# A change to a kernel

A Trainium2 kernel in raw Bass. Each change is traced through the code before it is run; then its result is given, and at the end why.

## The inputs

The reference program's inputs, by name, type and shape:

~~~text
L0_attn_hidden_states: float32 [2, 2048, 256]
L0_attn_wq: float32 [256, 1024]
L0_attn_wk: float32 [256, 1024]
L0_attn_wv: float32 [256, 1024]
L0_attn_wo: float32 [1024, 256]
L0_attn_rel_bias: float32 [32, 16]
L0_ffn_gate_w: float32 [8, 256]
L0_ffn_gate_b: float32 [8]
L0_ffn_expert_w: float32 [8, 256, 256]
L0_ffn_expert_b: float32 [8, 256]
~~~

## The kernel

This version passes the check below. Parts that the changes do not touch are left out, as marked.

~~~python
import numpy as np
import concourse.bass as bass
from concourse import mybir
from contextlib import ExitStack
B, S, D = 2, 2048, 256
H, DK = 16, 64
PAIRS = H // 2
NEG = -3.0e38
BUCKETS = 32
E = 8
KT = D // 128
TT = S // 128
QC = 512
CHUNKS = S // QC
QT = QC // 128
KC = S // 512
BAND = 3 * 128
EPS = 1e-5
# ... lines 19 to 25 left out
W_UNIT = 64.0
# ... lines 27 to 43 left out
YJ = QT // 2
RING = 8
SLOTS = B * CHUNKS
FILLS = 3 * 4
# ... lines 48 to 53 stand in the diff
WO_AT = 15
INV_UNIT = 512.0
SQ = 16
# ... lines 57 to 71 left out
def jobs_of(g):
    out = []
    for s, (kind, n) in sorted(JOBS.items()):
        if kind == "proj":
            if g % CHUNKS == CHUNKS - 1:
                continue
# ... lines 78 to 83 stand in the diff
    hot = (np.arange(BUCKETS)[:, None] == bucket[None, :]).astype(np.float32)
    onehot = np.zeros((BUCKETS, 2, 512), np.float32)
    onehot[:, 0, :511] = hot[:, ::-1]
# ... lines 87 to 101 left out
def layer(nc, x, w_pairs, wo, rel_bias, gate_wT, gate_b, expert_wT, expert_bT, onehot, rows, eye, out, w_scratch, t_scratch):
# ... lines 103 to 105 left out
    with ctx:
# ... lines 107 to 110 left out
        def sem(name):
            return ctx.enter_context(nc.semaphore(name))
        xh = sb("xh", [128, KT, B * S], f16)
        xl = sb("xl", [128, KT, B * S], f16)
# ... lines 115 to 118 left out
        tab = sb("tab", [128, 2, 9, 128], f32)
# ... lines 120 to 122 left out
        acc = [sb(f"acc{n}", [128, 2, QC], f32) for n in range(2)]
# ... lines 124 to 139 left out
        ident = sb("ident", [128, 128], f32)
# ... lines 141 to 152 left out
        mv = sb("mv", [128, TT, 2], f32)
# ... lines 154 to 157 left out
        psums = sb("psums", [128, KT, TT // 4], f32)
        pooled = sb("pooled", [128, KT], f32)
        gwT = sb("gwT", [128, KT, E], f32)
        eb = sb("eb", [128, FF], f32)
        g1 = sb("g1", [1, 8, E], f32)
        gate = sb("gate", [128, E], f32)
        qh, ql, kh, kl = [[qk[:, S * (2 * n + b):S * (2 * n + b + 1)] for b in range(B)] for n in range(4)]
        xr = qk[:, :].bitcast(f32).rearrange("p (t d) -> p t d", d=D)
        twin = ew16[:, 0, 0, :].bitcast(f32).rearrange("p (h n) -> p h n", h=2)
        kd = ew16[:, 0, 1, :].rearrange("p (b n k) -> p b n k", b=B, n=2)
        ewh, ewl = ew16[:, 0, :, :], ew16[:, 1, :, :]
        pflat = prob[:, :, :, :].rearrange("p r h q -> p (r h q)")
        ewf = pflat[:, 0:KT * FF * 128].rearrange("p (k n) -> p k n", k=KT)
        ge = prob[:, :, :, :].rearrange("p r h q -> p (r h) q")
# ... lines 172 to 178 stand in the diff
        pm = pb("pm", [128, 512], f32)
        consts_in = sem("consts_in")
        rel_in = sem("rel_in")
# ... lines 182 to 188 left out
        xr_in = [sem(f"xr_in{b}") for b in range(B)]
        ew_in = sem("ew_in")
        ew_hi = sem("ew_hi")
        ew_lo = sem("ew_lo")
# ... lines 193 to 233 left out
        y_add = sem("y_add")
        y_zero = sem("y_zero")
        lnv = sem("lnv")
        ln_add = sem("ln_add")
        ln_sq = sem("ln_sq")
        xn_ready = sem("xn_ready")
        tr_ready = sem("tr_ready")
        xh_a = sem("xh_a")
        xl_v = sem("xl_v")
        res = sem("res")
        gv = sem("gv")
        g_log = sem("g_log")
# ... lines 246 to 257 stand in the diff
        def step_of(n):
            g, s = divmod(n % STEPS, TT)
            return g, s, key_tiles(g % CHUNKS)[s]
# ... lines 261 to 269 left out
        def _(sp):
# ... lines 271 to 298 left out
            def inverse_in(G):
                sp.wait_ge(den_row, G + 1)
                for h in range(2):
                    sp.dma_start(den_c[32 * h:32 * h + 32, :], den_s[64 * h:64 * h + 1, :].rearrange("o (a b) -> o a b", b=SQ)).then_inc(den_in, 16)
                sp.wait_ge(inv_hi, G + 1)
                sp.wait_ge(inv_lo, G + 1)
                sp.wait_ge(inv_ready, G + 1)
                for n in range(2):
                    for h in range(2):
                        sp.dma_start(inv_r[2 * n + h:2 * n + h + 1, :].rearrange("o (a b) -> o a b", b=SQ),
                                     inv16[32 * h:32 * h + 32, n, :]).then_inc(inv_in, 16)
            max_in(0, 0)
            with sp.Fori(0, PAIRS) as i:
# ... lines 312 to 318 left out
                sp.dma_start(t2f[:, :, :], t_scratch[1, bass.ds(2 * i + 2, 2), :, :].rearrange("h p u -> p h u")).then_inc(t2_in, 16)
                sp.wait_ge(wo_lo, i + 1)
                sp.dma_start(wo_s[:, :], wo[bass.ds(i * 128, 128), :]).then_inc(wo_in, 16)
# ... lines 322 to 348 stand in the diff
                nc.gpsimd.tensor_tensor(inv16[:, 1, :], inv_c[:, :], inv16[:, 0, :], ALU.subtract).then_inc(inv_lo, 1)
            with pool.Fori(0, PAIRS) as i:
                for n in range(STEPS):
                    g, s, _ = step_of(n)
# ... lines 353 to 365 left out
            rest_of_inverse(G_ALL)
        @block.tensor
        def _(pe):
            def transposes(k):
                for g in range(GROUPS):
                    n = k * GROUPS + g
                    pe.wait_ge(xn_ready, n + 1)
                    if n >= 2:
                        pe.wait_ge(xh_a, KT * (n - 1))
                        pe.wait_ge(xl_v, KT * (n - 1))
# ... lines 376 to 382 stand in the diff
                    cols = slice(S * b + QC * (f % 4), S * b + QC * (f % 4) + QC)
                    terms = [(w[:, f // 4, k, :], t[:, k, cols]) for k in range(KT) for w, t in ((wh, xh), (wl, xh), (wh, xl))]
                    for n, (w, t) in enumerate(terms):
                        last = nc.tensor.matmul(bank, w, t, start=(n == 0), stop=(n == len(terms) - 1))
                else:
                    for t in range(4):
                        at = S * b + 128 * (4 * (f - 8) + t)
                        terms = [(t_[:, k, at:at + 128], w[:, 2, k, :]) for k in range(KT) for w, t_ in ((wh, xh), (wl, xh), (wh, xl))]
                        for n, (t_, w) in enumerate(terms):
                            last = nc.tensor.matmul(bank[:, 128 * t:128 * t + 128], t_, w, start=(n == 0), stop=(n == len(terms) - 1))
                last.then_inc(fill, 1)
# ... lines 394 to 429 left out
            def values(i, n):
# ... lines 431 to 436 left out
                for h in range(2):
                    last = nc.tensor.matmul(po[64 * h:64 * h + 64, :], v[:, g // CHUNKS, j, 64 * h:64 * h + 64],
                                            prob[:, n % RING, h, :], start=(s == 0), stop=(s == TT - 1))
                last.then_inc(pv_done, 1)
            def denominators(G, g):
                pe.wait_ge(sum_p, (G + 1) * SUMS)
                for h in range(2):
                    last = nc.tensor.matmul(pm[64 * h:64 * h + 64, :], unit[:, :], acc[(g + 1) % 2][:, h, :], start=True, stop=True)
                last.then_inc(den_ready, 1)
            def inverses(G):
                pe.wait_ge(inv_in, 64 * (G + 1))
                nc.tensor.matmul(pm[:, :], sel[:, :], inv_r[:, :], start=True, stop=True).then_inc(inv_ready, 1)
            def output(G, t, loads):
                if t == 0:
                    pe.wait_ge(o_lo, G + 1)
                    if loads is not None:
                        pe.wait_ge(wo_lo, loads)
                for n in range(2):
                    at = 128 * (2 * t + n)
                    terms = [(o16[:, 0, at:at + 128], wo16[:, 0, :]), (o16[:, 0, at:at + 128], wo16[:, 1, :]),
                             (o16[:, 1, at:at + 128], wo16[:, 0, :])]
                    for r, (o, w) in enumerate(terms):
                        last = nc.tensor.matmul(pm[:, D * n:D * n + D], o, w, start=(r == 0), stop=(r == len(terms) - 1))
                last.then_inc(y_ready, 1)
            def bank_left(i, g, job):
                s, kind, n = job
                G = i * SLOTS + g
                if kind == "den":
                    pe.wait_ge(den_row, G + 1)
                elif kind == "inv":
                    pe.wait_ge(o_lo, G + 1)
                elif kind == "y":
                    pe.wait_ge(y_add, G * YJ + n + 2)
                elif kind == "max":
                    pe.wait_ge(m_row, G + 2)
                elif n < 8:
# ... lines 473 to 553 left out
            pe.wait_ge(y_add, G_ALL * YJ + 1)
            denominators(G_ALL, 0)
            pe.wait_ge(den_row, G_ALL + 1)
            inverses(G_ALL)
            pe.wait_ge(o_lo, G_ALL + 1)
            for t in range(YJ):
                if t:
                    pe.wait_ge(y_add, G_ALL * YJ + t + 1)
                output(G_ALL, t, None)
            pe.wait_ge(y_add, (G_ALL + 1) * YJ + 1)
            def back(b, t):
                n = b * CHUNKS + t
                pe.wait_ge(ff_acc, (n + 1) * FF)
                if n:
                    pe.wait_ge(ft_out, n)
                for a in range(4):
                    for k in range(KT):
# ... lines 571 to 604 stand in the diff
                act.wait_ge(ln_add, k + 1)
                nc.scalar.activation(std[:, :], var[:, :], ACT.Sqrt).then_inc(ln_sq, 1)
            def high_tokens(k):
                for g in range(GROUPS):
                    act.wait_ge(tr_ready, k * GROUPS + g + 1)
                    for a in range(KT):
                        at = S * (k % B) + 512 * g
                        act.activation(xh[:, a, at:at + 512], st[:, 2 * (g % 2) + a, :], ACT.Copy,
                                       accum_out=psums[:, a, g:g + 1]).then_inc(xh_a, 1)
            def split_weights(k):
                act.wait_ge(w_in, 16 * (k + 1))
                nc.scalar.activation(wh[:, :, :, :], w3[:, :, :, :], ACT.Copy, scale=W_UNIT).then_inc(w_hi, 1)
# ... lines 617 to 661 left out
            def high_output(G):
                act.wait_ge(o_norm, G + 1)
                act.wait_ge(y_ready, G * YJ + 1)
                nc.scalar.activation(o16[:, 0, :], pm[:, :], ACT.Copy).then_inc(o_hi, 1)
# ... lines 666 to 687 left out
            with act.Fori(0, PAIRS) as i:
                bands = 0
                def rest(n):
# ... lines 691 to 708 left out
                    for at, kind, k in jobs_of(g):
                        if at == s:
                            if kind == "den":
                                sums_of_psum(G)
                            if kind == "proj":
                                high(1 - g // CHUNKS, k, pm[:, :], i * B + g // CHUNKS + 1)
                            elif kind == "max":
                                max_row(G + 1)
                for n in range(0, STEPS, 2):
                    g, s, _ = step_of(n)
                    ahead, u = piece_at(s)
                    rise_of_piece(i * SLOTS + g + ahead, (g + ahead) % SLOTS, u)
                    for m in (n + 2, n + 3):
# ... lines 722 to 748 stand in the diff
                base = k * LN_STEPS
                for t in range(TT):
                    nc.vector.bn_stats(stats[:, t, :], src[:, TT * b + t, :]).then_inc(lnv, 1)
                dve.wait_ge(lnv, base + TT)
                for t in range(TT):
                    nc.vector.bn_aggr(mv[:, t, :], stats[:, t, :]).then_inc(lnv, 1)
                dve.wait_ge(lnv, base + 2 * TT)
                nc.vector.tensor_scalar(var[:, :], mv[:, :, 1], EPS, None, ALU.add).then_inc(ln_add, 1)
                dve.wait_ge(ln_sq, k + 1)
                nc.vector.reciprocal(rstd[:, :], std[:, :]).then_inc(lnv, 1)
                dve.wait_ge(lnv, base + 2 * TT + 1)
                nc.vector.tensor_tensor(newton[:, :], rstd[:, :], rstd[:, :], ALU.mult).then_inc(lnv, 1)
                dve.wait_ge(lnv, base + 2 * TT + 2)
                nc.vector.tensor_tensor(newton[:, :], newton[:, :], var[:, :], ALU.mult).then_inc(lnv, 1)
                dve.wait_ge(lnv, base + 2 * TT + 3)
                nc.vector.tensor_scalar(newton[:, :], newton[:, :], -0.5, 1.5, ALU.mult, ALU.add).then_inc(lnv, 1)
                dve.wait_ge(lnv, base + 2 * TT + 4)
                nc.vector.tensor_tensor(rstd[:, :], rstd[:, :], newton[:, :], ALU.mult).then_inc(lnv, 1)
                dve.wait_ge(lnv, base + 2 * TT + 5)
            def low_tokens(k, g):
                for a in range(KT):
                    n = (k * GROUPS + g) * KT + a
                    at = S * (k % B) + 512 * g
                    dve.wait_ge(xh_a, n + 1)
                    nc.vector.tensor_tensor(xl[:, a, at:at + 512], st[:, 2 * (g % 2) + a, :], xh[:, a, at:at + 512],
                                            ALU.subtract).then_inc(xl_v, 1)
            def normalise(k, ln, src, b):
                for g in range(GROUPS):
                    if k * GROUPS + g >= 2:
# ... lines 778 to 784 stand in the diff
                        low_tokens(k, g - 1)
                low_tokens(k, GROUPS - 1)
                dve.wait_ge(xn_ready, (k + 1) * GROUPS)
                nc.vector.memset(g1[0:1, 6, 0:1], 0.0).then_inc(lnv, 1)
                dve.wait_ge(lnv, ln * LN_STEPS + 2 * TT + 6)
                nc.vector.memset(g1[0:1, 6, 1:2], 0.0).then_inc(lnv, 1)
            def residual(ln, r, b):
                for t in range(TT):
                    a = TT * b + t
                    last = nc.vector.tensor_scalar(y[:, a, :], y[:, a, :], mv[:, t, 0:1], rstd[:, t:t + 1], ALU.subtract, ALU.mult)
                last.then_inc(lnv, 1)
                dve.wait_ge(lnv, ln * LN_STEPS + 2 * TT + 6)
                dve.wait_ge(xr_in[b], 16)
                for t in range(TT):
                    a = TT * b + t
                    nc.vector.tensor_tensor(xr[:, a, :], xr[:, a, :], y[:, a, :], ALU.add).then_inc(res, 1)
                dve.wait_ge(res, r * TT + TT)
                nc.vector.memset(g1[0:1, 6, 1:2], 0.0).then_inc(lnv, 1)
# ... lines 803 to 855 left out
            def band(i, n, bands):
# ... lines 857 to 859 left out
                lo, hi, at = span
# ... lines 861 to 864 left out
                nc.vector.tensor_tensor(o, o, t1[:, :, at:at + hi - lo], ALU.add).then_inc(band_in, 1)
                return bands + 1
            def invert(G):
                dve.wait_ge(den_in, 32 * (G + 1))
                nc.vector.reciprocal(inv_c[:, :], den_c[:, :]).then_inc(den_inv, 1)
            def normalise_output(G):
                dve.wait_ge(inv_ready, G + 2)
                dve.wait_ge(o_out, G + 1)
                nc.vector.tensor_tensor(pm[:, :], o_raw[:, :], pm[:, :], ALU.mult).then_inc(o_norm, 1)
            def low_output(G):
                dve.wait_ge(o_hi, G + 1)
                nc.vector.tensor_tensor(o16[:, 1, :], pm[:, :], o16[:, 0, :], ALU.subtract).then_inc(o_lo, 1)
            def low_wo(k):
                dve.wait_ge(wo_hi, k + 1)
                nc.vector.scalar_tensor_tensor(wo16[:, 1, :], wo_s[:, :], W_UNIT, wo16[:, 0, :], ALU.mult, ALU.subtract).then_inc(wo_lo, 1)
            def add_output(G, g, t):
                at = ((g - 1) % SLOTS) * QT + 2 * t
                dve.wait_ge(y_ready, G * YJ + t + 2)
                dve.wait_ge(y_zero, 1)
                to = y[:, at:at + 2, :].rearrange("p a d -> p (a d)")
                nc.vector.scalar_tensor_tensor(to, pm[:, :], 1.0 / W_UNIT, to, ALU.mult, ALU.add).then_inc(y_add, 1)
            dve.wait_ge(rel_in, 64)
            dve.wait_ge(consts_in, 16 * 6)
            nc.vector.tensor_tensor(rb[:, 2, :], rb[:, 0, :], rb[:, 1, :], ALU.subtract).then_inc(set_v, 1)
            nc.vector.tensor_tensor(far[:, 2, :], far[:, 0, :], far[:, 1, :], ALU.subtract).then_inc(set_v, 1)
            dve.wait_ge(set_v, 2)
# ... lines 891 to 894 left out
            nc.vector.tensor_tensor(far[:, 4, :], far[:, 2, :], far[:, 3, :], ALU.subtract).then_inc(set_v, 1)
            dve.wait_ge(set_v, 5)
            nc.vector.tensor_scalar(far[:, 5, :], far[:, 3, :], rowc[:, 9:10], None, ALU.mult).then_inc(set_v, 1)
            dve.wait_ge(set_v, 6)
            for to, heads in ((0, H), (H, 2)):
                nc.vector.scalar_tensor_tensor(farv[:, 0, to:to + heads], far[:, 4, 0:heads], rowc[:, 10:11],
# ... lines 901 to 931 left out
            with dve.Fori(0, PAIRS) as i:
# ... lines 933 to 943 left out
                def rest(n):
# ... lines 945 to 952 left out
                    for at, kind, k in jobs_of(g):
                        if at == s:
                            if kind == "proj":
                                if k < 8:
                                    low(1 - g // CHUNKS, k, pm[:, :], i * B + g // CHUNKS + 1)
                            elif kind == "inv":
                                normalise_output(G)
                            elif kind == "y":
                                add_output(G, g, k)
                for n in range(0, STEPS, 2):
                    if n % TT == LOW_AT:
                        low_output(i * SLOTS + n // TT)
                    next_maximum(n)
                    bands = band(i, n + 2, bands)
                    next_maximum(n + 1)
# ... lines 968 to 989 stand in the diff
                nc.vector.tensor_copy(g1[0:1, 3, :], g1[0:1, 1, :]).then_inc(gv, 1)
                nc.vector.max(g1[0:1, 2, :], g1[0:1, 1, :]).then_inc(gv, 1)
                dve.wait_ge(gv, b * 11 + 5)
                nc.vector.tensor_scalar(g1[0:1, 4, 0:1], g1[0:1, 2, 0:1], -1.0, None, ALU.mult).then_inc(gv, 1)
                nc.vector.tensor_scalar(g1[0:1, 3, :], g1[0:1, 1, :], g1[0:1, 2, 1:2], None, ALU.is_ge).then_inc(gv, 1)
                dve.wait_ge(gv, b * 11 + 7)
                dve.wait_ge(g_exp, b + 1)
                nc.vector.tensor_tensor(g1[0:1, 5, :], g1[0:1, 5, :], g1[0:1, 3, :], ALU.mult).then_inc(gv, 1)
                dve.wait_ge(gv, b * 11 + 8)
                nc.vector.reduce_sum(g1[0:1, 4, 1:2], g1[0:1, 5, :], AX.X).then_inc(gv, 1)
                dve.wait_ge(gv, b * 11 + 9)
                nc.vector.reciprocal(g1[0:1, 4, 2:3], g1[0:1, 4, 1:2]).then_inc(gv, 1)
                dve.wait_ge(gv, b * 11 + 10)
                nc.vector.tensor_scalar(g1[0:1, 7, :], g1[0:1, 5, :], g1[0:1, 4, 2:3], None, ALU.mult).then_inc(gv, 1)
# ... lines 1004 to 1031 stand in the diff
    from concourse.bass_utils import run_bass_kernel_spmd
    c = np.ascontiguousarray
    onehot, rows, eye = shape_tables()
    ew, eb = np.asarray(L0_ffn_expert_w), np.asarray(L0_ffn_expert_b)
    w = np.stack([np.asarray(a).reshape(KT, 128, PAIRS, 128) for a in (L0_attn_wq, L0_attn_wk, L0_attn_wv)])
    w = w.transpose(3, 2, 0, 1, 4).reshape(PAIRS, 128, 3 * KT * 128)
    arrays = {
        "x": c(L0_attn_hidden_states), "w_pairs": c(np.concatenate([w, w[:1]])),
        "wo": c(L0_attn_wo), "rel_bias": c(L0_attn_rel_bias),
        "gate_wT": c(np.asarray(L0_ffn_gate_w).T), "gate_b": c(np.asarray(L0_ffn_gate_b).reshape(1, E)),
        "expert_wT": c(ew.reshape(E * D, D).T), "expert_bT": c(eb.reshape(FF, 128).T),
# ... lines 1043 to 1052 left out
~~~

## The check

Each version is built for the chip and then run in the instruction-level simulator with its race detector on. The run must end, and the outputs must be finite and agree with the reference within bounds. A version can fail by a data race, a semaphore race, a deadlock, NaN or inf, wrong values, a read of memory that it has not written, or a refusal by the build. The simulator fills memory that was never written with NaN and refuses most reads of bytes that still belong to an earlier tile.

## Change 1, to the kernel above

~~~diff
--- before.py
+++ after.py
@@ -48,6 +48,11 @@
 G_ALL = SLOTS * PAIRS
 FF = E * KT
 LN_STEPS = 2 * TT + 7
+LN_RES = [2, 4]
+LN_FF = [3, 5]
+LN_OUT, LN_LAST = 6, 7
+LN_OPS = 6
+GE = 16
 JOBS = {1: ("den", 0), 2: ("proj", 0), 4: ("proj", 1), 6: ("proj", 2), 8: ("inv", 0), 11: ("max", 0), 12: ("y", 0), 14: ("y", 1),
         15: ("proj", 3)}
 INV_AT, REST_AT, HIGH_AT, LOW_AT = 4, 6, 9, 10
@@ -78,6 +83,12 @@
             n += 4 * (g % CHUNKS)
         out.append((s, kind, n))
     return out
+def ln_call(k):
+    return TT if k < LN_LAST else TT // CHUNKS
+def ln_tiles(k):
+    return sum(ln_call(n) for n in range(B, k + 1))
+def at_unit(b, t, m):
+    return (b * CHUNKS + t) * FF + m
 def shape_tables():
     rp = np.arange(-255, 256)
     bucket = np.array([max(n for n in range(16) if BUCKET_FROM[n] <= abs(r)) + 16 * (r > 0) for r in rp])
@@ -172,7 +183,8 @@
         hot = pflat[0:BUCKETS, 0:1024].rearrange("p (n u) -> p n u", n=2)
         by_dist = pflat[0:H, 1024:2048].rearrange("p (n u) -> p n u", n=2)
         accf = acc
-        xn = [a[:, :, :].rearrange("p h q -> p (h q)") for a in acc]
+        xn = [v[:, b, :, :].rearrange("p (n t) d -> p n (t d)", n=2) for b in range(B)]
+        lnt = tab[:, :, :, :].rearrange("p h n u -> p (h n u)")
         st = pb("st", [128, 4, 512], f32)
         pre = pb("pre", [128, 2, 512], f32)
         po = pb("po", [128, 512], f32)
@@ -246,12 +258,20 @@
         g_exp = sem("g_exp")
         g_bc = sem("g_bc")
         gate_set = sem("gate_set")
+        e_stat = sem("e_stat")
+        e_aggr = sem("e_aggr")
+        e_inv = sem("e_inv")
+        yn_set = sem("yn_set")
         ff_ready = sem("ff_ready")
         gelu_done = sem("gelu_done")
         ff_acc = sem("ff_acc")
         ft_ready = sem("ft_ready")
         ft_out = sem("ft_out")
         out_done = sem("out_done")
+        def norm(k):
+            part = lnt[:, 13 * TT * (k - B):13 * TT * (k - B + 1)]
+            return (part[:, 0:6 * TT].rearrange("p (t n) -> p t n", n=6), part[:, 6 * TT:8 * TT].rearrange("p (t n) -> p t n", n=2),
+                    part[:, 8 * TT:13 * TT].rearrange("p (n t) -> p n t", t=TT))
         block = ctx.enter_context(nc.Block())
         NBAND = sum(band_span(c, j) is not None for c in range(CHUNKS) for j in range(TT)) * B
         GROUPS = TT // 4
@@ -322,27 +342,28 @@
                 for g in range(SLOTS):
                     inverse_in(i * SLOTS + g)
                     max_in(i * SLOTS + g + 1, (g + 1) % SLOTS)
-            inverse_in(G_ALL)
             sp.wait_ge(y_ready, YJ * G_ALL + 1)
             sp.wait_ge(exp_done, STEPS * PAIRS + 4)
             sp.wait_ge(pv_done, STEPS * PAIRS + RING)
             sp.wait_ge(sum_p, (G_ALL + 1) * SUMS)
             sp.wait_ge(m_in, 32 * (G_ALL + 1))
             sp.wait_ge(lo_v, 8 * (B * PAIRS + 1))
-            for b in range(B):
-                sp.dma_start(xr[:, TT * b:TT * b + TT, :], x[b, :, :].rearrange("(t p) d -> p t d", p=128)).then_inc(xr_in[b], 16)
-                if b == 0:
-                    sp.dma_start(ewf, expert_wT.rearrange("(k p) n -> p k n", p=128)).then_inc(ew_in, 16)
-            for b in range(B):
-                sp.wait_ge(res, (2 * b + 2) * TT)
-                sp.dma_start(out[b, :, :].rearrange("(t p) d -> p t d", p=128), xr[:, TT * b:TT * b + TT, :]).then_inc(out_done, 16)
-            sp.wait_ge(out_done, 16 * B)
+            sp.dma_start(xr[:, 0:TT, :], x[0, :, :].rearrange("(t p) d -> p t d", p=128)).then_inc(xr_in[0], 16)
+            sp.dma_start(ewf, expert_wT.rearrange("(k p) n -> p k n", p=128)).then_inc(ew_in, 16)
+            inverse_in(G_ALL)
+            sp.dma_start(xr[:, TT:2 * TT, :], x[1, :, :].rearrange("(t p) d -> p t d", p=128)).then_inc(xr_in[1], 16)
+            sp.wait_ge(res, 3 * GROUPS)
+            sp.dma_start(out[0, :, :].rearrange("(t p) d -> p t d", p=128), xr[:, 0:TT, :]).then_inc(out_done, 16)
+            for t in range(CHUNKS):
+                sp.wait_ge(res, 3 * GROUPS + t + 1)
+                sp.dma_start(out[1, QC * t:QC * t + QC, :].rearrange("(t p) d -> p t d", p=128),
+                             xr[:, TT + 4 * t:TT + 4 * t + 4, :]).then_inc(out_done, 16)
+            sp.wait_ge(out_done, 16 * (1 + CHUNKS))
         @block.gpsimd
         def _(pool):
             nc.gpsimd.memset(ones[:, :], 1.0).then_inc(set_pool, 1)
             nc.gpsimd.memset(unit[:, :], 1.0 / INV_UNIT).then_inc(set_pool, 1)
             nc.gpsimd.memset(wo16[:, :, :], 0.0).then_inc(wo_lo, 1)
-            pool.wait_ge(tr_ready, B * GROUPS)
             nc.gpsimd.memset(acc[1][:, :, :], 1.0).then_inc(sum_p, SUMS)
             def rest_of_inverse(G):
                 pool.wait_ge(inv_hi, G + 1)
@@ -376,7 +397,7 @@
                     for a in range(KT):
                         for t in range(4):
                             last = nc.tensor.transpose(st[:, 2 * (g % 2) + a, 128 * t:128 * t + 128],
-                                                       xn[g % 2][:, D * t + 128 * a:D * t + 128 * a + 128], ident[:, :])
+                                                       xn[k % B][:, g % 2, D * t + 128 * a:D * t + 128 * a + 128], ident[:, :])
                     last.then_inc(tr_ready, 1)
             def project(b, f, bank):
                 if f < 8:
@@ -571,34 +592,52 @@
                         last = nc.tensor.transpose(pre[:, a // 2, D * (a % 2) + 128 * k:D * (a % 2) + 128 * k + 128],
                                                    accf[t % 2][:, k, 128 * a:128 * a + 128], ident[:, :])
                 last.then_inc(ft_ready, 1)
-            for b in range(B):
-                if b:
-                    pe.wait_ge(gelu_done, CHUNKS * FF * b)
-                transposes(B + b)
+            def spare_transposes(k, g):
+                pe.wait_ge(xn_ready, k * GROUPS + g + 1)
+                pe.wait_ge(xh_a, KT * (k * GROUPS + g))
+                pe.wait_ge(xl_v, KT * (k * GROUPS + g))
+                for a in range(KT):
+                    for t in range(4):
+                        last = nc.tensor.transpose((po, pm)[a][:, 128 * t:128 * t + 128],
+                                                   xn[k % B][:, g % 2, D * t + 128 * a:D * t + 128 * a + 128], ident[:, :])
+                last.then_inc(tr_ready, 1)
+            def gate_log(b):
                 pe.wait_ge(gv, b * 11 + 2)
                 for k in range(KT):
                     last = nc.tensor.matmul(pm[0:1, 0:E], pooled[:, k:k + 1], gwT[:, k, :], start=(k == 0), stop=(k == KT - 1))
                 last.then_inc(g_log, 1)
+            def gate_rows(b):
                 pe.wait_ge(gv, b * 11 + 11)
                 nc.tensor.matmul(pm[:, 0:E], ones[0:1, :], g1[0:1, 7, :], start=True, stop=True).then_inc(g_bc, 1)
-                pe.wait_ge(ew_hi, 1)
-                pe.wait_ge(ew_lo, 1)
-                pe.wait_ge(xh_a, (B + b + 1) * KT * GROUPS)
-                pe.wait_ge(xl_v, (B + b + 1) * KT * GROUPS)
+            def expert(b, t, m):
+                n = at_unit(b, t, m)
+                if n >= 4:
+                    pe.wait_ge(gelu_done, n - 3)
+                cols = slice(S * b + QC * t, S * b + QC * t + QC)
+                terms = [(w[:, k, 128 * m:128 * m + 128], a[:, k, cols]) for k in range(KT) for w, a in ((ewh, xh), (ewl, xh), (ewh, xl))]
+                for r, (w, a) in enumerate(terms):
+                    last = nc.tensor.matmul(st[:, n % 4, :], w, a, start=(r == 0), stop=(r == len(terms) - 1))
+                last.then_inc(ff_ready, 1)
+            transposes(B)
+            pe.wait_ge(ew_hi, 1)
+            pe.wait_ge(ew_lo, 1)
+            for b in range(B):
                 for t in range(CHUNKS):
+                    pe.wait_ge(xh_a, KT * ((B + b) * GROUPS + t + 1))
+                    pe.wait_ge(xl_v, KT * ((B + b) * GROUPS + t + 1))
                     for m in range(FF):
-                        n = (b * CHUNKS + t) * FF + m
-                        if n >= 4:
-                            pe.wait_ge(gelu_done, n - 3)
-                        cols = slice(S * b + QC * t, S * b + QC * t + QC)
-                        terms = [(w[:, k, 128 * m:128 * m + 128], a[:, k, cols]) for k in range(KT)
-                                 for w, a in ((ewh, xh), (ewl, xh), (ewh, xl))]
-                        for r, (w, a) in enumerate(terms):
-                            last = nc.tensor.matmul(st[:, n % 4, :], w, a, start=(r == 0), stop=(r == len(terms) - 1))
-                        last.then_inc(ff_ready, 1)
-                    if t:
-                        back(b, t - 1)
-                back(b, CHUNKS - 1)
+                        expert(b, t, m)
+                        if (t, m) == (0, 11):
+                            gate_log(b)
+                        if (t, m) == (0, 15):
+                            gate_rows(b)
+                        if m == 5 and b * CHUNKS + t:
+                            back(b - (t == 0), (t - 1) % CHUNKS)
+                        if b == 0 and t == CHUNKS - 1 and m % 4 == 2:
+                            if m == 2:
+                                pe.wait_ge(gate_set, 1)
+                            spare_transposes(B + 1, m // 4)
+            back(B - 1, CHUNKS - 1)
         @block.scalar
         def _(act):
             def ln_sqrt(k):
@@ -722,27 +761,80 @@
                         bands = probs(i, m, bands)
                     rest(n)
                     rest(n + 1)
+            def norm_sqrt(k):
+                act.wait_ge(ln_add, k + 1)
+                _, _, rows_k = norm(k)
+                nc.scalar.activation(rows_k[:, 1, 0:ln_call(k)], rows_k[:, 0, 0:ln_call(k)], ACT.Sqrt).then_inc(ln_sq, 1)
+            def norm_tile(k, n, to, src):
+                _, _, rows_k = norm(k)
+                return nc.scalar.activation(to, src, ACT.Identity, bias=rows_k[:, 4, n:n + 1], scale=rows_k[:, 2, n:n + 1])
+            def norm_in_place(k, b, first, tiles):
+                act.wait_ge(e_inv, LN_OPS * (k - B + 1))
+                for n in tiles:
+                    last = norm_tile(k, n - first, y[:, TT * b + n, :], y[:, TT * b + n, :])
+                return last
+            def norm_tokens(k, b, g):
+                act.wait_ge(e_inv, LN_OPS * (LN_FF[b] - B + 1))
+                act.wait_ge(tr_ready, k * GROUPS + max(g - 1, 0))
+                for t in range(4):
+                    last = norm_tile(LN_FF[b], 4 * g + t, xn[b][:, g % 2, D * t:D * t + D], xr[:, TT * b + 4 * g + t, :])
+                last.then_inc(xn_ready, 1)
+            def high_spare(k, g):
+                act.wait_ge(tr_ready, k * GROUPS + g + 1)
+                act.wait_ge(gv, 2)
+                for a in range(KT):
+                    at = S * (k % B) + 512 * g
+                    act.activation(xh[:, a, at:at + 512], (po, pm)[a][:, :], ACT.Copy, accum_out=psums[:, a, g:g + 1]).then_inc(xh_a, 1)
+            norm_sqrt(LN_RES[0])
             sums_of_psum(G_ALL)
+            for g in range(GROUPS):
+                norm_in_place(LN_RES[0], 0, 0, range(4 * g, 4 * g + 4)).then_inc(yn_set, 1)
             high_inverse(G_ALL)
-            high_output(G_ALL)
             act.wait_ge(ew_in, 16)
             nc.scalar.activation(ewh, ewf, ACT.Copy, scale=W_UNIT).then_inc(ew_hi, 1)
+            norm_sqrt(LN_FF[0])
+            high_output(G_ALL)
+            high_tokens(B)
+            norm_sqrt(LN_RES[1])
+            act.wait_ge(ew_lo, 1)
             for b in range(B):
-                ln_sqrt(B + 3 * b)
-                ln_sqrt(B + 3 * b + 1)
-                high_tokens(B + b)
-                act.wait_ge(gv, b * 11 + 6)
-                nc.scalar.activation(g1[0:1, 5, :], g1[0:1, 1, :], ACT.Exp, bias=g1[0:1, 4, 0:1]).then_inc(g_exp, 1)
-                if b == 0:
-                    act.wait_ge(ew_lo, 1)
-                for m in range(CHUNKS * FF):
-                    n = b * CHUNKS * FF + m
-                    act.wait_ge(ff_ready, n + 1)
-                    if n >= 8:
-                        act.wait_ge(ff_acc, n - 7)
-                    nc.scalar.activation(ge[:, n % 8, :], st[:, n % 4, :], ACT.Gelu, bias=eb[:, m % FF:m % FF + 1],
-                                         scale=1.0 / W_UNIT).then_inc(gelu_done, 1)
-                ln_sqrt(B + 3 * b + 2)
+                for t in range(CHUNKS):
+                    for m in range(FF):
+                        n = at_unit(b, t, m)
+                        if (b, t, m) == (0, 0, 0):
+                            for g in range(GROUPS):
+                                norm_in_place(LN_RES[1], 1, 0, range(4 * g, 4 * g + 4)).then_inc(yn_set, 1)
+                        if (t, m) == (0, 14):
+                            act.wait_ge(gv, b * 11 + 6)
+                            nc.scalar.activation(g1[0:1, 5, :], g1[0:1, 1, :], ACT.Exp, bias=g1[0:1, 4, 0:1]).then_inc(g_exp, 1)
+                        if (b, t, m) == (0, 2, 2):
+                            norm_sqrt(LN_FF[1])
+                        if (b, t) == (0, 2) and m in (8, 11):
+                            norm_tokens(B + 1, 1, m // 9)
+                        if (b, t) == (0, 3):
+                            if m % 4 == 3:
+                                high_spare(B + 1, m // 4)
+                            if m in (4, 8):
+                                norm_tokens(B + 1, 1, 2 + m // 8)
+                        if (b, t, m) == (1, 1, 0):
+                            norm_sqrt(LN_OUT)
+                        if (b, t) == (1, 1) and m in (6, 8, 10, 12):
+                            g = (m - 6) // 2
+                            norm_in_place(LN_OUT, 0, 0, range(4 * g, 4 * g + 4)).then_inc(yn_set, 1)
+                        if b == 1 and t >= 1:
+                            c = t - 1
+                            if (t, m) in ((1, 14), (2, 10), (3, 10)):
+                                norm_sqrt(LN_LAST + c)
+                            if (t, m) in ((1, 15), (2, 12), (3, 12)):
+                                norm_in_place(LN_LAST + c, 1, 4 * c, range(4 * c, 4 * c + 4)).then_inc(yn_set, 1)
+                        act.wait_ge(ff_ready, n + 1)
+                        if n >= GE:
+                            act.wait_ge(ff_acc, n - GE + 1)
+                        nc.scalar.activation(ge[:, n % GE, :], st[:, n % 4, :], ACT.Gelu, bias=eb[:, m:m + 1],
+                                             scale=1.0 / W_UNIT).then_inc(gelu_done, 1)
+            c = CHUNKS - 1
+            norm_sqrt(LN_LAST + c)
+            norm_in_place(LN_LAST + c, 1, 4 * c, range(4 * c, 4 * c + 4)).then_inc(yn_set, 1)
         @block.vector
         def _(dve):
             def statistics(k, src, b):
@@ -778,7 +870,7 @@
                         dve.wait_ge(tr_ready, k * GROUPS + g - 1)
                     for t in range(4):
                         a = 4 * g + t
-                        last = nc.vector.tensor_scalar(xn[g % 2][:, D * t:D * t + D], src[:, TT * b + a, :], mv[:, a, 0:1],
+                        last = nc.vector.tensor_scalar(xn[b][:, g % 2, D * t:D * t + D], src[:, TT * b + a, :], mv[:, a, 0:1],
                                                        rstd[:, a:a + 1], ALU.subtract, ALU.mult)
                     last.then_inc(xn_ready, 1)
                     if g:
@@ -968,22 +1060,62 @@
                     bands = band(i, n + 3, bands)
                     rest(n)
                     rest(n + 1)
-            invert(G_ALL)
-            normalise_output(G_ALL)
-            low_output(G_ALL)
-            for t in range(YJ):
-                add_output(G_ALL, 0, t)
-            dve.wait_ge(ew_hi, 1)
-            nc.vector.scalar_tensor_tensor(ewl, ewf, W_UNIT, ewh, ALU.mult, ALU.subtract).then_inc(ew_lo, 1)
-            dve.wait_ge(y_add, (G_ALL + 1) * YJ + 1)
-            for b in range(B):
-                statistics(B + 3 * b, y, b)
-                residual(B + 3 * b, 2 * b, b)
-                statistics(B + 3 * b + 1, xr, b)
-                normalise(B + b, B + 3 * b + 1, xr, b)
+            def tile_sums(k, n, src):
+                sums, _, _ = norm(k)
+                nc.vector.bn_stats(sums[:, n, :], src).then_inc(e_stat, 1)
+            def variances(k):
+                sums, means, rows_k = norm(k)
+                dve.wait_ge(e_stat, ln_tiles(k))
+                for n in range(ln_call(k)):
+                    nc.vector.bn_aggr(means[:, n, :], sums[:, n, :]).then_inc(e_aggr, 1)
+                dve.wait_ge(e_aggr, ln_tiles(k))
+                nc.vector.tensor_scalar(rows_k[:, 0, 0:ln_call(k)], means[:, 0:ln_call(k), 1], EPS, None, ALU.add).then_inc(ln_add, 1)
+            def deviations(k):
+                _, means, rows_k = norm(k)
+                var_k, std_k, inv_k, step_k, less_k = [rows_k[:, n, 0:ln_call(k)] for n in range(5)]
+                base = LN_OPS * (k - B)
+                dve.wait_ge(ln_sq, k + 1)
+                nc.vector.reciprocal(inv_k, std_k).then_inc(e_inv, 1)
+                dve.wait_ge(e_inv, base + 1)
+                nc.vector.tensor_tensor(step_k, inv_k, inv_k, ALU.mult).then_inc(e_inv, 1)
+                dve.wait_ge(e_inv, base + 2)
+                nc.vector.tensor_tensor(step_k, step_k, var_k, ALU.mult).then_inc(e_inv, 1)
+                dve.wait_ge(e_inv, base + 3)
+                nc.vector.tensor_scalar(step_k, step_k, -0.5, 1.5, ALU.mult, ALU.add).then_inc(e_inv, 1)
+                dve.wait_ge(e_inv, base + 4)
+                nc.vector.tensor_tensor(inv_k, inv_k, step_k, ALU.mult).then_inc(e_inv, 1)
+                dve.wait_ge(e_inv, base + 5)
+                nc.vector.scalar_tensor_tensor(less_k, means[:, 0:ln_call(k), 0], -1.0, inv_k, ALU.mult, ALU.mult).then_inc(e_inv, 1)
+            def add_rows(b, g, done):
+                at = TT * b + 4 * g
+                dve.wait_ge(yn_set, done)
+                to = xr[:, at:at + 4, :].rearrange("p t d -> p (t d)")
+                nc.vector.tensor_tensor(to, to, y[:, at:at + 4, :].rearrange("p t d -> p (t d)"), ALU.add).then_inc(res, 1)
+            def add_and_sum(b, g):
+                add_rows(b, g, b * GROUPS + g + 1)
+                dve.wait_ge(res, b * GROUPS + g + 1)
+                for t in range(4):
+                    tile_sums(LN_FF[b], 4 * g + t, xr[:, TT * b + 4 * g + t, :])
+            def tokens(b, g):
+                _, means, rows_k = norm(LN_FF[b])
+                k = B + b
+                if g >= 2:
+                    dve.wait_ge(tr_ready, k * GROUPS + g - 1)
+                for t in range(4):
+                    n = 4 * g + t
+                    last = nc.vector.tensor_scalar(xn[b][:, g % 2, D * t:D * t + D], xr[:, TT * b + n, :], means[:, n, 0:1],
+                                                   rows_k[:, 2, n:n + 1], ALU.subtract, ALU.mult)
+                last.then_inc(xn_ready, 1)
+            def low_spare(k, g):
+                for a in range(KT):
+                    at = S * (k % B) + 512 * g
+                    dve.wait_ge(xh_a, (k * GROUPS + g) * KT + a + 1)
+                    nc.vector.tensor_tensor(xl[:, a, at:at + 512], (po, pm)[a][:, :], xh[:, a, at:at + 512], ALU.subtract).then_inc(xl_v, 1)
+            def pool_tokens(b):
                 dve.wait_ge(xh_a, (B + b + 1) * KT * GROUPS)
                 for k in range(KT):
                     nc.vector.reduce_sum(pooled[:, k:k + 1], psums[:, k, :], AX.X).then_inc(gv, 1)
+            def gate_of(b):
                 dve.wait_ge(g_log, b + 1)
                 nc.vector.scalar_tensor_tensor(g1[0:1, 1, :], pm[0:1, 0:E], 1.0 / S, g1[0:1, 0, :], ALU.mult, ALU.add).then_inc(gv, 1)
                 dve.wait_ge(gv, b * 11 + 3)
@@ -1004,28 +1136,98 @@
                 dve.wait_ge(g_bc, b + 1)
                 nc.vector.tensor_copy(gate[:, :], pm[:, 0:E]).then_inc(gate_set, 1)
                 dve.wait_ge(gate_set, b + 1)
-                def ft_copy(t):
-                    dve.wait_ge(ft_ready, b * CHUNKS + t + 1)
-                    nc.vector.tensor_copy(y[:, TT * b + 4 * t:TT * b + 4 * t + 4, :].rearrange("p a d -> p (a d)"),
-                                          pre[:, :, :].rearrange("p a n -> p (a n)")).then_inc(ft_out, 1)
-                for m in range(CHUNKS * FF):
-                    t, e, o = m // FF, m // KT % E, m % KT
-                    n = b * CHUNKS * FF + m
-                    dve.wait_ge(gelu_done, n + 1)
-                    if e:
-                        dve.wait_ge(ff_acc, n - KT + 1)
-                        nc.vector.scalar_tensor_tensor(accf[t % 2][:, o, :], ge[:, n % 8, :], gate[:, e:e + 1], accf[t % 2][:, o, :],
-                                                       ALU.mult, ALU.add).then_inc(ff_acc, 1)
+            def expert_sum(b, t, m):
+                e, o, n = m // KT, m % KT, at_unit(b, t, m)
+                dve.wait_ge(gelu_done, n + 1)
+                if e:
+                    dve.wait_ge(ff_acc, n - KT + 1)
+                    nc.vector.scalar_tensor_tensor(accf[t % 2][:, o, :], ge[:, n % GE, :], gate[:, e:e + 1], accf[t % 2][:, o, :],
+                                                   ALU.mult, ALU.add).then_inc(ff_acc, 1)
+                else:
+                    if b * CHUNKS + t >= 2:
+                        dve.wait_ge(ft_ready, b * CHUNKS + t - 1)
+                    nc.vector.tensor_scalar(accf[t % 2][:, o, :], ge[:, n % GE, :], gate[:, e:e + 1], None, ALU.mult).then_inc(ff_acc, 1)
+            def ft_copy(b, t):
+                dve.wait_ge(ft_ready, b * CHUNKS + t + 1)
+                nc.vector.tensor_copy(y[:, TT * b + 4 * t:TT * b + 4 * t + 4, :].rearrange("p a d -> p (a d)"),
+                                      pre[:, :, :].rearrange("p a n -> p (a n)")).then_inc(ft_out, 1)
+            def chunk_sums(b, c):
+                dve.wait_ge(ft_out, b * CHUNKS + c + 1)
+                for t in range(4):
+                    if b:
+                        tile_sums(LN_LAST + c, t, y[:, TT + 4 * c + t, :])
                     else:
-                        if b * CHUNKS + t >= 2:
-                            dve.wait_ge(ft_ready, b * CHUNKS + t - 1)
-                        nc.vector.tensor_scalar(accf[t % 2][:, o, :], ge[:, n % 8, :], gate[:, e:e + 1], None, ALU.mult).then_inc(ff_acc, 1)
-                    if t and m % FF == FF - 1:
-                        ft_copy(t - 1)
-                ft_copy(CHUNKS - 1)
-                dve.wait_ge(ft_out, b * CHUNKS + CHUNKS)
-                statistics(B + 3 * b + 2, y, b)
-                residual(B + 3 * b + 2, 2 * b + 1, b)
+                        tile_sums(LN_OUT, 4 * c + t, y[:, 4 * c + t, :])
+            def last_rows(c):
+                deviations(LN_LAST + c)
+                add_rows(1, c, 3 * GROUPS + c + 1)
+            for n in range(TT):
+                tile_sums(LN_RES[0], n, y[:, n, :])
+            variances(LN_RES[0])
+            deviations(LN_RES[0])
+            invert(G_ALL)
+            dve.wait_ge(xr_in[0], 16)
+            for g in range(GROUPS):
+                add_and_sum(0, g)
+            variances(LN_FF[0])
+            normalise_output(G_ALL)
+            deviations(LN_FF[0])
+            low_output(G_ALL)
+            for g in range(GROUPS):
+                tokens(0, g)
+                if g:
+                    low_tokens(B, g - 1)
+                if g == 1:
+                    dve.wait_ge(ew_hi, 1)
+                    nc.vector.scalar_tensor_tensor(ewl, ewf, W_UNIT, ewh, ALU.mult, ALU.subtract).then_inc(ew_lo, 1)
+            low_tokens(B, GROUPS - 1)
+            for t in range(YJ):
+                add_output(G_ALL, 0, t)
+            dve.wait_ge(y_add, (G_ALL + 1) * YJ + 1)
+            pool_tokens(0)
+            for n in range(TT):
+                tile_sums(LN_RES[1], n, y[:, TT + n, :])
+            variances(LN_RES[1])
+            deviations(LN_RES[1])
+            gate_of(0)
+            dve.wait_ge(xr_in[1], 16)
+            for b in range(B):
+                for t in range(CHUNKS):
+                    for m in range(FF):
+                        if (b, t, m) == (1, 0, 0):
+                            pool_tokens(1)
+                            gate_of(1)
+                        expert_sum(b, t, m)
+                        if m == 6 and b * CHUNKS + t:
+                            ft_copy(b - (t == 0), (t - 1) % CHUNKS)
+                        if (b, t) == (0, 1) and m in (4, 7, 10, 13):
+                            add_and_sum(1, (m - 4) // 3)
+                        if (b, t, m) == (0, 1, 15):
+                            variances(LN_FF[1])
+                        if (b, t, m) == (0, 2, 3):
+                            deviations(LN_FF[1])
+                        if (b, t) == (0, 3) and m % 4 == 3:
+                            low_spare(B + 1, m // 4)
+                        if (b, t) == (1, 0) and 8 <= m < 12:
+                            chunk_sums(0, m - 8)
+                        if (b, t, m) == (1, 0, 12):
+                            variances(LN_OUT)
+                        if (b, t, m) == (1, 1, 2):
+                            deviations(LN_OUT)
+                        if (b, t) == (1, 1) and m in (8, 10, 12, 14):
+                            add_rows(0, (m - 8) // 2, 2 * GROUPS + (m - 8) // 2 + 1)
+                        if b == 1 and t >= 1:
+                            if m == 7:
+                                chunk_sums(1, t - 1)
+                            if m == 9:
+                                variances(LN_LAST + t - 1)
+                            if (t, m) in ((1, 15), (2, 14), (3, 14)):
+                                last_rows(t - 1)
+            c = CHUNKS - 1
+            ft_copy(B - 1, c)
+            chunk_sums(1, c)
+            variances(LN_LAST + c)
+            last_rows(c)
 def kernel(L0_attn_hidden_states, L0_attn_wq, L0_attn_wk, L0_attn_wv, L0_attn_wo, L0_attn_rel_bias,
            L0_ffn_gate_w, L0_ffn_gate_b, L0_ffn_expert_w, L0_ffn_expert_b):
     import concourse.bacc as bacc
~~~

### Trace

1. The hunks in order.
- Constants: LN_RES, LN_FF, LN_OUT, LN_LAST, LN_OPS, and GE = 16. Helpers: `ln_call`, `ln_tiles`, `at_unit`.
- `xn` moves from `acc` to `v`, and `lnt` is a view of `tab`.
- New semaphores are e_stat, e_aggr, e_inv and yn_set. `norm(k)` slices `lnt`.
- SP: `inverse_in(G_ALL)` moves behind the waits and two loads, and stores go out per chunk.
- Pool: the `tr_ready` wait before the `acc[1]` memset goes.
- PE: transposes read `xn[k % B]`. The tail gets `spare_transposes` (po, pm), gate pieces and a merged expert loop.
- ACT: the tail is reordered, with in-place normalisation, and `ge` has 16 slots.
- DVE: the tail is reordered. Token work now stands before the two last `add_output` calls.

2. Does `norm(k)` fit in `tab`? `tab` holds 2·9·128 = 2304 f32. k runs from 2 to 10, so the last part is columns 1664 to 1872. Inside a part, 6·16 + 2·16 + 5·16 = 208 = 13·16. It fits. The last readers of `tab` are in left-out lines.

3. Do the new counters match their waits? `tile_sums` and `variances` run in the order 2, 3, 4, 5, 6, 7 to 10. `ln_tiles(2)` = 16, `ln_tiles(3)` = 32, `ln_tiles(10)` = 5·16 + 4·4 = 96. `deviations` increments e_inv six times, with waits base+1 to base+5 between, and `norm_in_place` waits for 6(k−1). For k = 2 that is 6. These agree.

4. Is `xn` in `v` of the right shape? `v` is indexed `v[:, g // CHUNKS, j, 64 * h:...]` with 16 tiles of 128, so half a batch is 8·128 = 1024 = 4·D elements. The dtype of `v` is in a left-out line. At the start, each batch has its own view.

5. Pool's removed wait protected `acc` while it held `xn`. `xn` is no longer there, so that reason is gone.

6. Are `ge` slots 8 to 15 free? `ewf` is 2·16·128 = 4096 columns, slots 0 to 7. ACT waits `ew_in` and then `ew_lo` before the first Gelu. SP issues the ewf load after `pv_done`, `exp_done` and `sum_p`, so the old `prob` readers are behind it in all 16 slots.

7. Can SP still feed the last inverse? `inverse_in(G_ALL)` now follows `y_ready >= YJ * G_ALL + 1`, `exp_done`, `pv_done`, `sum_p`, `m_in`, `lo_v`. These are loop-end values and none names an increment that the last inverse produces. SP passes on.

8. DVE's tail start. Sixteen `tile_sums`, `variances(2)` give ln_add = 3. ACT's `norm_sqrt(2)` gives ln_sq = 3, and `deviations(2)` reaches e_inv = 6. ACT then does `sums_of_psum(G_ALL)`; PE has passed `y_add >= G_ALL * YJ + 1` and run `denominators`. ACT normalises the four groups, raising yn_set to 4. DVE runs `invert` after SP's den_in, then `add_and_sum(0, g)`, `variances(3)`. ACT runs `high_inverse` and the ewh copy, then `norm_sqrt(3)`. PE runs `inverses`, DVE `normalise_output` and `deviations(3)`, ACT `high_output`, DVE `low_output`. No wait is circular up to here: o_lo reaches G_ALL + 1.

9. PE from there, in lines the diff does not touch. G_ALL = 8·8 = 64, YJ = 2. After `pe.wait_ge(o_lo, G_ALL + 1)`, `output(G_ALL, 0, None)` runs and y_ready becomes 130. For t = 1 PE meets `pe.wait_ge(y_add, G_ALL * YJ + t + 1)`, that is y_add ≥ 130. The 64 earlier slots make 128 increments through `add_output`. Is there a starting increment? `pe.wait_ge(y_add, G_ALL * YJ + 1)` before `denominators` asks for 129, and `bank_left` asks for `G * YJ + n + 2` after add n of slot G, so the count starts at 1. Value 130 is thus exactly the add of `add_output(G_ALL, 0, 0)`. Afterwards PE also waits `(G_ALL + 1) * YJ + 1` = 131 before `transposes(B)`.

10. What does DVE do between `low_output(G_ALL)` and `add_output(G_ALL, 0, 0)`? The loop `for g in range(GROUPS)` runs first, GROUPS = 4.
- g = 0: `tokens(0, 0)` has no wait, and xn_ready becomes 9.
- g = 1: `tokens(0, 1)` has no tr_ready wait, xn_ready becomes 10. Then `low_tokens(B, 0)`: n = (2·4 + 0)·2 + 0 = 16, so `dve.wait_ge(xh_a, n + 1)` wants 17.

11. Who raises xh_a to 17? The first two token calls gave 2·4·2 = 16. The 17th is ACT's `high_tokens(B)`, g = 0, behind `act.wait_ge(tr_ready, k * GROUPS + g + 1)` = 9. tr_ready stands at 8 from k = 0 and 1. The ninth comes from `transposes(B)` on PE.

12. Could PE reach `transposes(B)` another way? It is called after the `def`s in the tail, behind both y_add waits of step 9. PE's program has no branch around them, and a PE wait holds the instructions behind it. `spare_transposes` is later still. So PE waits for DVE's `add_output`, DVE waits for xh_a from ACT, ACT waits for tr_ready from PE. The ring is closed.

13. Could another increment open it? `xh_a` is incremented in `high_tokens` and `high_spare`; the latter serves B + 1 in the expert loop. `y_add` after the loop comes only from `add_output(G_ALL, ...)`, which stands after `low_tokens(B, GROUPS - 1)`. In the old order `add_output` stood before all token work, and that is what the move loses. Even if y_add started one higher, PE's wait for 131 would still need at least one add from DVE.

14. The remaining places, briefly. `expert` for b = 0 is gated on xh_a and xl_v per chunk, and Gelu slot reuse waits `ff_acc >= n - 15` with GE = 16, which matches. `spare_transposes` into po and pm waits `gate_set`, and `back(0, 3)` falls at (1, 0, 5) with `ft_copy(0, 3)` at m = 6. None of it is reached.

15. Weighing: up to `low_output(G_ALL)` the traced waits can be met. The PE, DVE and ACT ring then holds on every schedule, since each engine takes its instructions in program order. No earlier certain fault was found; the dtype of `v` and the last uses of `tab` stay unseen. The forecast is a hang, with PE at y_add 130, DVE at xh_a 17 and ACT at tr_ready 9.

Verdict before the run: it deadlocks (chance of passing: 3 in 100).

### Result

The version deadlocked.

~~~text
DeadlockException: Deadlock detected!
simulate(): machine quiescent with 42 timeline(s) still parked — deadlock:
  core 0 I-10073: parked on SemWait { wait: SyncWait { sync_type: semaphore, id: 163, ant_name: Some("xh_a"), wait_mode: sem_ge_imm, wait_value: Some(17), wait_reg: None }, receive_overhead_ns: 7 }
  core 0 I-10849: parked on SemWait { wait: SyncWait { sync_type: semaphore, id: 96, ant_name: Some("barrier_Pool_Activation_PE_DVE_SP_gather"), wait_mode: sem_ge_imm, wait_value: Some(4), wait_reg: None }, receive_overhead_ns: 8 }
  core 0 I-271: parked on SemWait { wait: SyncWait { sync_type: semaphore, id: 165, ant_name: Some("res"), wait_mode: sem_ge_imm, wait_value: Some(12), wait_reg: None }, receive_overhead_ns: 0 }
[cut]
~~~

## Trying a fix

Steps 9 to 13 found it: I-10073 parks DVE on `xh_a` at 17; the message is cut before PE's park. The `add_output` pair must precede `tokens`. The same slip recurs in `last_rows`: ACT needs `e_inv` 36 before Gelu (1, 1, 15), but `deviations(7)` stands behind that Gelu.

~~~diff
--- before.py
+++ after.py
@@ -1174,4 +1174,6 @@
             deviations(LN_FF[0])
             low_output(G_ALL)
+            for t in range(YJ):
+                add_output(G_ALL, 0, t)
             for g in range(GROUPS):
                 tokens(0, g)
@@ -1182,6 +1184,4 @@
                     nc.vector.scalar_tensor_tensor(ewl, ewf, W_UNIT, ewh, ALU.mult, ALU.subtract).then_inc(ew_lo, 1)
             low_tokens(B, GROUPS - 1)
-            for t in range(YJ):
-                add_output(G_ALL, 0, t)
             dve.wait_ge(y_add, (G_ALL + 1) * YJ + 1)
             pool_tokens(0)
@@ -1222,6 +1222,8 @@
                             if m == 9:
                                 variances(LN_LAST + t - 1)
+                            if (t, m) in ((1, 14), (2, 11), (3, 11)):
+                                deviations(LN_LAST + t - 1)
                             if (t, m) in ((1, 15), (2, 14), (3, 14)):
-                                last_rows(t - 1)
+                                add_rows(1, t - 1, 3 * GROUPS + t)
             c = CHUNKS - 1
             ft_copy(B - 1, c)
~~~

The adds raise `y_add` to 131 without needing `xh_a`, so PE reaches `transposes(B)`. `deviations` now follows ACT's `norm_sqrt` and precedes the Gelu behind `norm_in_place`: m = 14 before 15, and 11 before 12. The `e_inv` order and the `yn_set` targets 13, 14 and 15 are unchanged. The remaining risk is a race that the deadlock hid, most likely over `tab`, `po` or `v`, whose earlier uses stand partly in left-out lines. The printed waits otherwise balance. Chance of passing: 77 in 100.

The patched version failed with a data race.

~~~text
PsumBankConflict: PSUM bank conflict (core 0): PE WRITE(st) and the earlier Activation READ(st) both use PSUM bank 0, partitions 0-31, and nothing orders them: the earlier instruction is Activation instruction #1877 and engine PE is only synchronized with Activation instructions through #1876. Two engines may not access one 2048-byte PSUM bank within the same 32-partition quadrant at the same time, reads included and whether or not their bytes overlap (here partitions 0-127 on Activation and 0-127 on PE): the bank is one single-ported RAM per partition and the hardware does not arbitrate. On trn2 the NEFF runs to completion and NRT reports TRAINIUM_NC_ERROR_TYPE_PSUM_COLLISION (NRT_EXEC_COMPLETED_WITH_ERR, code 1004), a colliding read can return corrupted data and a colliding Activation or DVE write is mostly dropped; measured for every pairing of a PE write, an Activation read or write and a DVE read or write in one block, clean across quadrants and across banks. Order the two with a semaphore wait, or put them on different banks. (neuron-cc's scheduler fences such pairs, in a pass 
~~~

### A second try, on top of the first

The run ends in a conflict instead of the hang; the first patch was not enough, for another fault now shows. PE writes `st` bank 0 unordered against Activation #1877; PE is synchronised only through #1876. The message is cut after that. `transposes(B)` fills banks 0 and 1 for g = 2, and 2 and 3 for g = 3. Its last waits are 20 on `xh_a` and `xl_v`, the reads of g = 0 and 1. `expert(0, 0, 0)` has no `gelu_done` wait, and its loop asks for 18. #1877 is thus likely read 21, g = 2, a = 0. The change replaced the old waits for all groups by per-chunk ones, which guard the operands but not the banks. A repair needs 24 on both counters, covering DVE's reads too, once before the first expert.

~~~diff
--- before.py
+++ after.py
@@ -620,4 +620,6 @@
                 last.then_inc(ff_ready, 1)
             transposes(B)
+            pe.wait_ge(xh_a, KT * (B + 1) * GROUPS)
+            pe.wait_ge(xl_v, KT * (B + 1) * GROUPS)
             pe.wait_ge(ew_hi, 1)
             pe.wait_ge(ew_lo, 1)
~~~

The counts of 24 cover every read of `st` by `high_tokens(B)` and `low_tokens(B, g)`, so all four banks are free before the first expert. Neither engine needs an expert to reach them, so no new ring forms. Experts from n = 4 on wait `gelu_done`, and spare groups guard `po` and `pm` by their own counts. The remaining risk is another hidden race in the expert tail, on `pre`, `pm` or a buffer whose earlier uses are left out. Chance of passing: 77 in 100.

The patched version passed the check.

The last run confirms that the two patches together pass the check; the version was not run on a chip. They cure the faults, but the `last_rows` split was never tested alone. DVE's adds no longer stand behind the token work. One wait for 24 also holds experts 0 to 2, whose banks need 21, 22 and 23, so 24 before the first expert is more than the banks need. It also makes the per-chunk waits of batch 0 redundant, since they ask for at most 24. "must precede `tokens`" is too strong: before `low_tokens(B, 0)` suffices. "The printed waits otherwise balance" was false. For the first spare group, `gate_set` guards `pm`.

## Why change 1 failed

A wait holds the later instructions of its engine, so no increment behind a ring can open it. The code shows this rule, and the old order kept it: both adds stood before all token work. A chip would hang too; the Trainium skill's page "Debugging Trainium Hangs" names unsatisfiable semaphore waits as a cause.

The run after the first patch shows a second rule. An engine that writes a PSUM bank must be ordered against the other engines' accesses to the same 32-partition quadrants of that bank, reads included, not only after the writes of its own operands. The old loop waited for all groups of the batch on `xh_a` and `xl_v`, and so freed the banks too; before the first expert the change kept only the counts for the first chunk. The Trainium skill's page "PSUM — Partial Sum Buffer" says that a chip does not arbitrate such accesses: the kernel runs on and ends with a collision error, and a colliding read can return wrong data.

The trace in hindsight. The forecast was right. Steps 9 to 12 decided it and hold; the values `y_add` 130 and `tr_ready` 9 are derived, not in the printed part of the message. Step 14 is too brief: it passes over the ring at `last_rows`, which is read from the code and was never run unmended, and it checks the first chunk's `expert` for its operands but not for the `st` banks that it overwrites. The run after the first patch brought that bank fault out. Step 1 says that stores go out per chunk, but that holds for batch 1 only; batch 0 is stored whole. Steps 2 and 4 rest partly on left-out lines about `tab` and `v`; the patched version passed with both uses unchanged. Step 7's answer about SP is confirmed: SP reached the `res` wait, beyond `inverse_in(G_ALL)`.

To carry over. When work on one engine is moved ahead of an increment that another engine waits for, follow each wait inside the moved work to its producer and check that this producer does not stand behind that same increment. Do this for every moved block, since one ring can hide another. When a wait is narrowed, list all that the old one protected, the readers of a reused bank as well as the operands.
